# A change to a kernel

A Trainium2 kernel in raw Bass. Each change is traced through the code before it is run; then its result is given, and at the end why.

## The inputs

From the reference program:

~~~python
kernel_name = 'mk_conv_preact_d4_conv_nchw32_r4_dac04b'
~~~

The reference program's inputs, by name, type and shape:

~~~text
x: float32 [16, 32, 64, 64]
L0_conv_weight: float32 [32, 32, 3, 3]
L0_conv_bias: float32 [32]
L1_conv_weight_ih: float32 [96, 96]
L1_conv_bias_ih: float32 [96]
L1_conv_weight_hh: float32 [96, 32]
L1_conv_bias_hh: float32 [96]
L2_conv_w_real: float32 [32, 32, 16, 16]
L2_conv_w_imag: float32 [32, 32, 16, 16]
L3_conv_kernel_re: float32 [32, 32, 64, 33]
L3_conv_kernel_im: float32 [32, 32, 64, 33]
L3_conv_bias: float32 [32, 1, 1]
~~~

## The kernel

This version passes the check below. Parts that the changes do not touch are left out, as marked.

~~~python
import numpy as np
import concourse.bass as bass
from concourse import mybir
from contextlib import ExitStack
F32 = mybir.dt.float32
ALU = mybir.AluOpType
ACT = mybir.ActivationFunctionType
B, C, H, W = 16, 32, 64, 64
HM = 4
H4 = H // HM
P = HM * C
ROWS = H4 * W
KW = W // 2
NYQ = W // 2 + 1
PADK = NYQ + 1
MODES = 16
GB = 4
NG = B // GB
TILE = 2 * HM * B
XT = 2 * B
CHUNK_T = 16
CHUNK = CHUNK_T * XT
NCHUNK = 2 * H * 4 // CHUNK_T
PLANES = 3 * HM * B
EPS = 1e-5
WARM_X, WARM_CONV_NORM, WARM_SCAN_END, WARM_OPERAND, WARM_SQUARES, WARM_NORM = 6, 8, 8, 16, 8, 16
# ... lines 27 to 35 left out
    at = np.where(k < KW, 8 * (k // 8) + 2 * (k % 4) + (k // 4) % 2, KW)
# ... lines 37 to 52 left out
KEPT_COLS = dict(ident=P, ih=P, iw=2 * W)
FORWARD_COLS = dict(fw=4 * PADK, fh=2 * H)
def program(nc, x, conv_w, conv_b, scan_wi, scan_wh, scan_b, w2, w3, w9, out_b, group_d, const_d, out):
    ctx = ExitStack()
    with ctx:
        def sem(name):
            return ctx.enter_context(nc.semaphore(name))
        def sb(name, cols):
            return ctx.enter_context(nc.sbuf_tensor(name, [P, cols], F32))
# ... lines 62 to 72 left out
        psum = ctx.enter_context(nc.psum_tensor("psum", [P, 8, 512], F32))
        cm = {}
        for buf, widths in ((kept, KEPT_COLS), (forward_m, FORWARD_COLS)):
            at = 0
            for k, n in widths.items():
                cm[k] = buf[:, at:at + n]
                at += n
        at = [0]
        def sm(n):
            at[0] += n
            return small[:, at[0] - n:at[0]]
# ... lines 84 to 99 left out
        PADW = W + 2
        upper = [spec[:, i * H4 * PADW:(i + 1) * H4 * PADW] for i in range(2)]
        lower = [spec[:, (2 + i) * H4 * PADW:(3 + i) * H4 * PADW] for i in range(2)]
        HB = B * H4 // 2
        off = 4 * H4 * PADW
        def scan_buf():
            nonlocal off
            off += HB
            return spec[:, off - HB:off]
        state = [scan_buf() for _ in range(2)]
        upper_e = spec[:, off:off + 4 * HB]
        lower_e = spec[:, off + 4 * HB:off + 8 * HB]
        off += 8 * HB
        def edges_of(h, parity):
            at_ = (2 * parity + h) * HB
            return upper_e[:, at_:at_ + HB], lower_e[:, at_:at_ + HB]
        gr, gz, gn, pre1, pre2, keep, mix = [[scan_buf() for _ in range(2)] for _ in range(7)]
        bias_z = spec[:, off:off + 4 * C]
        columns = work[:, 0:B * ROWS]
# ... lines 119 to 150 left out
        cur_first = [sem(f"cur_first{h}") for h in range(2)]
        cur_in = [sem(f"cur_in{parity}") for parity in range(2)]
        state_ready = [sem(f"state_ready{h}") for h in range(2)]
        sedge_ready = [sem(f"sedge_ready{h}") for h in range(2)]
        h_sum = [sem(f"h_sum{h}") for h in range(2)]
        lower_ready = [sem(f"lower_ready{h}") for h in range(2)]
        r_sum, z_sum, n_sum = [[sem(f"{g}_sum{h}") for h in range(2)] for g in "rzn"]
        r_gate, z_gate, n_gate = [[sem(f"{g}_gate{h}") for h in range(2)] for g in "rzn"]
# ... lines 159 to 183 left out
        def steps_mean(n):
            return 1 + n + 2
        def steps_var(n):
            return steps_mean(n) + 3
        def steps_all(n):
            return steps_var(n) + 2
        KGN = steps_all(GB)
        EXTRA0 = steps_all(1) + steps_all(GB - 1) - KGN
        HALF_ADDED = 4 + 15 - 4
        L2_ADDED = 3 + 2 * HALF_ADDED
        STAT3 = 11
        ENERGY = 8.0 / (H * W) ** 2
        ds = bass.ds
        def images(j, n=GB):
            return image[:, ds(j * (GB * ROWS), n * ROWS)]
        def sc0_ready(j, u):
            return steps_all(1) if j is None and u == 0 else EXTRA0 + KGN * (1 if j is None else j + 1)
        def rows_of(buf, u):
            return buf[u % 2].rearrange("p (h w) -> p h w", w=PADW)[:, :, 1:1 + W]
        def source(j, u):
            return image[:, ds(j * (GB * ROWS) + u * ROWS, ROWS)].rearrange("p (h w) -> p h w", w=W)
        def to_cols(op, j, u, cols, *func, **kw_):
            dst = columns.rearrange("p (w b h) -> p w b h", b=B, h=H4)[:, cols, ds(j * GB + u, 1), :] \
                .rearrange("p w o h -> p (o h) w")
            src = image[:, ds(j * (GB * ROWS) + u * ROWS, ROWS)].rearrange("p (h w) -> p h w", w=W)[:, :, cols]
            return op(dst, src, *func, **kw_)
        def to_stage(copy, j, q, *func, rows_=slice(0, H4)):
            src = images(j)[:, q * 2 * ROWS:(q + 1) * 2 * ROWS].rearrange("p (b h w) -> p b h w", b=2, w=W)
            dst = stage[:, q * 2 * ROWS:(q + 1) * 2 * ROWS].rearrange("p (h b w) -> p b h w", b=2, w=W)
            return copy(dst[:, :, rows_], src[:, :, rows_], *func)
        def by_channel(copy, dst, n, *func):
            to = dst.rearrange("p (c m e) -> p m c e", m=P, e=2)[:, 16 * n:16 * n + 16]
            return copy(to, psum[:, n, :].rearrange("p (m c e) -> p m c e", m=16, e=2), *func)
        def to_by_h(copy, k, q, ri, *func):
            banks, chans = (2, 3) if k < 5 else (1, 2)
            at_ = (2 * k + 4) % 8
            src = psum[H * q:H * q + H, at_:at_ + banks, 0:4 * PADK * chans] \
                .rearrange("p n (c r m e) -> p n c r m e", c=chans, r=2, e=2)[:, :, :, ri]
            dst = by_h[H * ri:H * ri + H, :].rearrange("p (q m c e) -> p q m c e", q=2, c=C, e=2) \
                [:, q, :, 6 * k:6 * k + banks * chans].rearrange("p m (n c) e -> p n c m e", n=banks)
            return copy(dst, src, *func)
        def to_spectrum(copy, j, n, *func):
            if n < 8:
                g, t = n // 4, n % 4
                src = psum[:, n, :].rearrange("p (b r k) -> p b r k", b=GB, r=2)
                dst = spec[:, :].rearrange("p (g k t r b) -> p g t b r k", g=2, k=H, t=4, r=2)
                dst = dst[:, g, t, ds(j * GB, GB)]
            else:
                src = psum[:, 0, 0:2 * 16 * GB].rearrange("p (b r k) -> p b r k", b=GB, r=2)
                dst = spec9.rearrange("p (k r b) -> p b r k", k=16, r=2)[:, ds(j * GB, GB)]
            return copy(dst, src, *func)
        rstd_bank = psum[:, 5, 256:256 + B]
        def positive(multiply, slot, m, columns_, dev):
            src = columns_[C * m:C * m + C, :].rearrange("p (t r b) -> p t r b", r=2, b=B)
            dst = diag[slot][C * m:C * m + C, :].rearrange("p (t k q b) -> p t k q b", k=3, q=4, b=B)[:, :, 1:3, m, :]
            scale = dev[C * m:C * m + C, :].unsqueeze(1).unsqueeze(1).broadcast_to([C, CHUNK_T, 2, B])
            return multiply(dst, src, scale, ALU.mult)
        def negative(activation, slot, m):
            d = diag[slot][C * m:C * m + C, :].rearrange("p (t k q b) -> p t k q b", k=3, q=HM, b=B)
            return activation(d[:, :, 0, m, :], d[:, :, 2, m, :], ACT.Copy, scale=-1.0)
        def chunk(c):
            return spec[:, ds(c * CHUNK, CHUNK)]
        def low_result(t, m, half):
            return psum[C * t:C * t + C, 2 * half:2 * half + 2, :] \
                .rearrange("p n (k r q b) -> p (n k) r q b", k=4, r=2, q=4)[:, :, :, m, :]
        def low_copy(m, half):
            return l2_copy[C * m:C * m + C, half * CHUNK // 2:(half + 1) * CHUNK // 2] \
                .rearrange("p (k r b) -> p k r b", r=2, b=B)
        def add_low(add, t, m, half):
            res = low_copy(m, half) if t == 3 else low_result(t, m, half)
            low = spec[C * m:C * m + C, 2 * half * CHUNK:2 * (half + 1) * CHUNK] \
                .rearrange("p (k t r b) -> p k t r b", t=4, r=2, b=B)[:, :, t]
            return add(low, low, res, ALU.add)
        ON_POOL = [(3, m) for m in range(HM)]
        BY_ACT, BY_DVE = (0, 1, 3, 4, 6, 7), (2, 5)
        T_ORDER = (4, 6, 0, 2, 5, 7, 1, 3)
        def to_kw(copy, k, x_, ri, *func):
            src = psum[H * x_:H * x_ + H, 2 * k:2 * k + 2, :].rearrange("p n (o r h e) -> p (n o) r h e", o=4, r=2, e=2)[:, :, ri]
            dst = by_kw[H * ri:H * ri + H, :].rearrange("p (x h o e) -> p x o h e", x=2, o=C, e=2)[:, x_, 8 * k:8 * k + 8]
            return copy(dst, src, *func)
        block = ctx.enter_context(nc.Block())
        @block.sync
        def _(sp):
            for u in range(GB):
                sp.dma_start(image[:, u * ROWS:(u + 1) * ROWS], x[:, u * ROWS:(u + 1) * ROWS]).then_inc(x_first[u], 16)
            sp.wait_ge(conv_w_in, 16 * 6)
            for j in range(1, NG):
                sp.dma_start(images(j), x[:, j * GB * ROWS:(j + 1) * GB * ROWS]).then_inc(x_in[j], 16)
            sp.wait_ge(scan_zeroed, 1)
            sv = scan_m[:, :].rearrange("p (k m) -> p k m", m=P)
            for hi in range(HM):
                lo, up = max(0, hi - 1), min(HM, hi + 2)
                sp.dma_start(sv[C * hi:C * hi + C, 0:3, C * lo:C * up],
                             scan_wi[:, :, C * (lo - hi + 1):C * (up - hi + 1)]).then_inc(scan_w_in, 16)
                sp.dma_start(sv[C * hi:C * hi + C, 3:5, C * hi:C * hi + C], scan_wh[:, 0:2]).then_inc(scan_w_in, 16)
                sp.dma_start(sv[C * hi:C * hi + C, 6, C * hi:C * hi + C], scan_wh[:, 2]).then_inc(scan_w_in, 16)
            sp.dma_start(sv[P - C:P, 3:6, 0:C], scan_wi[:, :, 2 * C:3 * C]).then_inc(scan_w_in, 16)
            sp.dma_start(sv[0:C, 3:6, P - C:P], scan_wi[:, :, 0:C]).then_inc(scan_w_in, 16)
            sp.dma_start(kept[:, :], const_d[:, 0:sum(KEPT_COLS.values())]).then_inc(const_in, 16)
            sp.dma_start(forward_m, const_d[:, sum(KEPT_COLS.values()):]).then_inc(const_in, 16)
            SIDES = ((upper_e, slice(0, P // 2)), (lower_e, slice(P // 2, P)))
            def first_current(h):
                for e, q in SIDES:
                    sp.dma_start(e[q, 2 * HB + h * HB:2 * HB + (h + 1) * HB],
                                 columns[q, 2 * HB + h * HB:2 * HB + (h + 1) * HB]).then_inc(cur_first[h], 16)
            def current(w, parity):
                for e, q in SIDES:
                    sp.dma_start(e[q, parity * 2 * HB:(parity + 1) * 2 * HB],
                                 columns[q, ds(w * (2 * HB), 2 * HB)]).then_inc(cur_in[parity], 16)
            sp.wait_ge(pads_zeroed, 12)
            sp.wait_ge(columns_ready, B // 2)
            first_current(0)
            sp.wait_ge(columns_ready, B)
            sp.wait_ge(last_columns, 1)
            first_current(1)
            current(2, 0)
            with sp.Fori(0, (W - 4) // 2) as i:
                for k in range(2):
                    for h in range(2):
                        sp.wait_ge(z_sum[h], i * 2 + (k + 1))
                    current(i * 2 + (k + 3), (k + 1) % 2)
            for h in range(2):
                sp.wait_ge(z_sum[h], W - 3)
            current(W - 1, 1)
            sp.wait_ge(state_ready[0], W)
            sp.wait_ge(state_ready[1], W)
            sp.dma_start(w2_m, w2).then_inc(w2_in, 16)
            for i in range(4):
                sp.wait_ge(l2_done, i + 1)
                sp.dma_start(w3_m[i], w3[:, i * 1024:(i + 1) * 1024]).then_inc(w3_in[i], 16)
            sp.wait_ge(mix_done, 1)
            sp.dma_start(w3_m[0], w9).then_inc(w3_in[0], 16)
            with sp.Fori(1, NCHUNK // 4) as q:
                for i in range(4):
                    sp.wait_ge(mix_done, q * 4 + (i - 2))
                    slot = (i + 1) % 4
                    sp.dma_start(w3_m[slot], w3[:, ds(q * 4096 + i * 1024, 1024)]).then_inc(w3_in[slot], 16)
            with sp.Fori(0, NG - 1) as j:
                sp.wait_ge(image_done, j * 16 + 16)
                sp.dma_start(out[:, ds(j * (GB * ROWS), GB * ROWS)], images(j)).then_inc(stored, 16)
            last = (NG - 1) * GB * ROWS
            for i in range(4):
                sp.wait_ge(image_done, (NG - 1) * 16 + 4 * (i + 1))
                band = [t[:, last:last + GB * ROWS].rearrange("p (b i m) -> p b i m", b=GB, i=4)[:, :, i] for t in (out, image)]
                sp.dma_start(band[0], band[1]).then_inc(stored, 16)
            sp.wait_ge(stored, 16 * (NG + 3))
        @block.gpsimd
        def _(pool):
            pool.dma_start(group_m[:, :], group_d).then_inc(group_in, 16)
            for hm in range(HM):
                q = slice(C * hm, C * hm + C)
                pool.dma_start(bias_c[q, :], conv_b).then_inc(conv_b_in, 16)
            for hm in range(HM):
                q = slice(C * hm, C * hm + C)
                pool.dma_start(bias_o[q, :], out_b).then_inc(small_in, 16)
                pool.dma_start(bias_s[q, :], scan_b).then_inc(small_in, 16)
            nc.gpsimd.memset(scan_m[:, :], 0.0).then_inc(scan_zeroed, 1)
            def normalise_parts(j, u, first=False):
                pool.wait_ge(stat0, sc0_ready(None if first else j, u))
                if not (first and u < 2):
                    pool.wait_ge(conv_done, j * 8 + 2 * (u - 1))
                up, lo, x_ = rows_of(upper, u), rows_of(lower, u), source(j, u)
                parts = ((slice(P - C, P), up[P - C:P, 1:H4], x_[P - C:P, 0:H4 - 1]),
                         (slice(C, 2 * C), lo[C:2 * C], x_[C:2 * C]),
                         (slice(0, C), lo[0:C, 0:H4 - 1], x_[0:C, 1:H4]))
                for i, (q, to, of) in enumerate(parts):
                    before = 3 * (j * GB + u) + i
                    if before:
                        pool.wait_ge(norm_pool, before)
                    nc.gpsimd.tensor_scalar(to, of, sc0[q, u:u + 1], sh0[q, u:u + 1],
                                            ALU.mult, ALU.add).then_inc(norm_pool, 1)
            pool.wait_ge(scan_zeroed, 1)
            pool.wait_ge(pads_zeroed, 12)
            for u in range(GB):
                normalise_parts(0, u, True)
            for t in range(GB, B):
                normalise_parts(t // GB, t % GB)
            pool.wait_ge(norm_pool, 3 * B)
            def lower_edge(h, parity):
                return edges_of(h, parity)[1].rearrange("p (b h) -> p b h", h=H4)[0:C, :, 0:H4 - 1]
            def below(buf):
                return buf.rearrange("p (b h) -> p b h", h=H4)[0:C, :, 1:H4]
            def add_state(h, w):
                col = image[:, h * (B // 2 * ROWS):(h + 1) * (B // 2 * ROWS)] \
                    .rearrange("p (n w) -> p n w", w=W)[:, :, ds(w, 1)]
                nc.gpsimd.tensor_tensor(col, col, state[h].unsqueeze(2), ALU.add).then_inc(added[h], 1)
            def scan_step(h, w, parity):
                pool.wait_ge(keep_ready[h], w)
                pool.wait_ge(mix_ready[h], w)
                nc.gpsimd.tensor_tensor(lower_edge(h, parity), below(mix[h]), below(keep[h]),
                                        ALU.subtract).then_inc(lower_ready[h], 1)
                pool.wait_ge(state_ready[h], w + 1)
                add_state(h, w)
            for h in range(2):
                pool.wait_ge(state_ready[h], 1)
                nc.gpsimd.tensor_copy(lower_edge(h, 1), below(state[h])).then_inc(lower_ready[h], 1)
                add_state(h, 0)
            with pool.Fori(0, W // 2 - 1) as i:
                for k in range(2):
                    for h in range(2):
                        scan_step(h, i * 2 + (k + 1), k)
            for h in range(2):
                scan_step(h, W - 1, 0)
            pool.wait_ge(t_done, 8)
            to_stage(nc.gpsimd.tensor_copy, 1, 0).then_inc(staged[0], 1)
            with pool.Fori(2, NG) as j:
                pool.wait_ge(t_done, j * 8)
                for q in range(2):
                    to_stage(nc.gpsimd.tensor_copy, j, q).then_inc(staged[q], 1)
            pool.wait_ge(w_done, 6 * NG)
            for i in range(2):
                nc.gpsimd.memset(diag[i], 0.0).then_inc(diag_zeroed, 1)
            pool.wait_ge(diag_zeroed, 2)
            pool.wait_ge(h_act, 6 * NG)
            pool.wait_ge(h_dve, 3 * NG)
            pool.wait_ge(stat2, B + 9)
            for c in range(4):
                if c >= 2:
                    pool.wait_ge(l2_done, c - 1)
                positive(nc.gpsimd.tensor_tensor, c % 2, 3, chunk(c), rstd).then_inc(l2_pool, 1)
            for half in range(2):
                pool.wait_ge(l2_moved, HM * (half + 1))
                pool.wait_ge(sq_done, 2 * half + 3)
                for i, (t, m) in enumerate(ON_POOL):
                    pool.wait_ge(*((l2_pool_added, half * HM + i) if i or half else (l2_pool, 4)))
                    add_low(nc.gpsimd.tensor_tensor, t, m, half).then_inc(l2_pool_added, 1)
            pool.wait_ge(l2_pool_added, HM * 2)
            nc.gpsimd.memset(diag[2], 0.0).then_inc(diag_zeroed, 1)
            pool.wait_ge(sq_summed, 4)
            nc.gpsimd.memset(diag[3], 0.0).then_inc(diag_zeroed, 1)
            pool.wait_ge(diag_zeroed, 4)
            pool.wait_ge(l2_added, L2_ADDED)
            pool.wait_ge(stat3, STAT3)
            for s_ in range(5):
                if s_ == 4:
                    pool.wait_ge(mix_done, 1)
                positive(nc.gpsimd.tensor_tensor, s_ % 4, 3, spec9 if s_ == 4 else chunk(s_), rstd).then_inc(pos_pool, 1)
            with pool.Fori(1, NCHUNK // 4) as q:
                for i in range(4):
                    pool.wait_ge(mix_done, q * 4 + (i - 2))
                    positive(nc.gpsimd.tensor_tensor, (i + 1) % 4, 3, chunk(q * 4 + i), rstd).then_inc(pos_pool, 1)
            pool.wait_ge(y_moved, NCHUNK)
            pool.wait_ge(sym, 20)
            pool.wait_ge(pos_pool, NCHUNK + 1)
            with pool.Fori(2, NG) as j:
                pool.wait_ge(a_done, j * 8)
                nc.gpsimd.tensor_copy(ystage.rearrange("p (n b) -> p n b", b=GB),
                                      spec[:, :].rearrange("p (n b) -> p n b", b=B)[:, :, ds(j * GB, GB)]
                                      ).then_inc(ystaged, 1)
        @block.tensor
        def _(pe):
            mm = nc.tensor.matmul
            cv = conv_m[:, :].rearrange("p (k m) -> p k m", m=P)
            sv = scan_m[:, :].rearrange("p (k m) -> p k m", m=P)
            def keep_warm(n, data):
                for _ in range(n):
                    mm(psum[:, 4, 0:P], data, data, start=True, stop=True)
            def sum0_of(lo, n, need):
                pe.wait_ge(stat0, need)
                mm(psum[:, 7, 2 * lo:2 * (lo + n)], group_m[:, :], mv0[:, 2 * lo:2 * (lo + n)],
                   start=True, stop=True).then_inc(sum0, 1)
            def sum1_of(lo, n, need):
                pe.wait_ge(stat1, need)
                mm(psum[:, 6, 2 * lo:2 * (lo + n)], group_m[:, :], mv1[:, 2 * lo:2 * (lo + n)],
                   start=True, stop=True).then_inc(sum1, 1)
            def conv_group(j, first, last):
                for u in range(GB):
                    if u == 1 and not first:
                        sum1_of(0, GB, (j - 1) * KGN + steps_mean(GB))
                    if u == 3 and not last:
                        sum0_of(0, GB, (j + 1) * KGN + (EXTRA0 + steps_mean(GB)))
                    both = [b_[u % 2].rearrange("p (h w) -> p h w", w=PADW) for b_ in (upper, lower)]
                    pe.wait_ge(norm_act, j * (2 * GB) + 2 * (u + 1))
                    pe.wait_ge(norm_pool, j * (3 * GB) + 3 * (u + 1))
                    for half in range(2):
                        n = 2 * u + half
                        if not (first and n < 4):
                            pe.wait_ge(conv_added, j * 8 + (n - 3))
                        for kx in range(3):
                            for i, rows_ in enumerate(both):
                                o = slice(i * (P // 2), (i + 1) * (P // 2))
                                last_mm = mm(psum[o, n % 4, :], cv[:, kx, o], rows_[:, 8 * half:8 * half + 8, kx:kx + W],
                                             start=kx == 0, stop=kx == 2)
                        last_mm.then_inc(conv_done, 1)
                    if first and u == 0:
                        sum0_of(1, GB - 1, steps_all(1) + steps_mean(GB - 1))
            pe.wait_ge(group_in, 16)
            sum0_of(0, 1, steps_mean(1))
            pe.wait_ge(pads_zeroed, 12)
            keep_warm(WARM_X, upper_e[0:96, 0:HB])
            pe.wait_ge(conv_w_in, 16 * 6)
            conv_group(0, True, False)
            with pe.Fori(1, NG - 1) as j:
                conv_group(j, False, False)
            pe.wait_ge(const_in, 32)
            pe.wait_ge(bias_spread, 4)
            for g in range(4):
                for row in (C, 2 * C):
                    last = mm(psum[row:row + C, 5, P * g:P * g + P], bias_z[:, C * g:C * g + C], cm["ident"],
                              start=True, stop=True)
            last.then_inc(bias_turned, 1)
            conv_group(NG - 1, False, True)
# ... lines 486 to 489 left out
            HALVES = [slice(i * (P // 2), (i + 1) * (P // 2)) for i in range(2)]
            def from_state(h, w, g):
                if g == 0:
                    pe.wait_ge(state_ready[h], w)
                for o in HALVES:
                    mm(psum[o, 4 * h + g, 0:HB], sv[:, g, o], state[h], start=True, stop=False)
            def from_edges(h, g, parity, starts=False):
                for o, e in zip(HALVES, edges_of(h, parity)):
                    last = mm(psum[o, 4 * h + g, 0:HB], sv[:, 3 + g, o], e, start=starts, stop=True)
                return last
            def half_step(h, w, parity, nth):
                from_state(h, w, 0)
                from_state(h, w, 2)
                if nth is None:
                    pe.wait_ge(cur_first[h], 32)
                else:
                    pe.wait_ge(cur_in[parity], nth * 32)
                pe.wait_ge(sedge_ready[h], w)
                pe.wait_ge(lower_ready[h], w)
                from_edges(h, 0, parity).then_inc(r_sum[h], 1)
                from_edges(h, 3, parity, True).then_inc(h_sum[h], 1)
                from_edges(h, 2, parity).then_inc(n_sum[h], 1)
                from_state(h, w, 1)
                from_edges(h, 1, parity).then_inc(z_sum[h], 1)
            pe.wait_ge(scan_w_in, 16 * 14)
            pe.wait_ge(bias_written, 2)
# ... lines 516 to 598 left out
            def tiles(weights, planes, bank, done, starts=True):
                wt = weights.rearrange("p (t r o) -> p t r o", r=2, o=C)
                pl = planes.rearrange("p (t m) -> p t m", m=PLANES)
                for k in range(CHUNK_T // 4):
                    for r, from_, to in ((0, 64, 192), (1, 0, 128)):
                        for q in range(4):
                            o = psum[C * q:C * q + C, bank, TILE * k:TILE * k + TILE]
                            t = 4 * k + q
                            last = mm(o, wt[:, t, r, :], pl[:, t, from_:to], start=starts and k == 0 and r == 0,
                                      stop=r == 1, skip_group_check=True)
                last.then_inc(done, 1)
            def sum_squares(s_):
                pe.wait_ge(sq_done, s_ + 2 + s_ // 4)
                mm(psum[:, 6 + s_ // 4, :], group_m, squares[s_], start=s_ % 4 == 0, stop=s_ % 4 == 3
                   ).then_inc(sq_summed, 1)
# ... lines 614 to 629 left out
            keep_warm(WARM_NORM, cm["ident"])
            def mix(s_, slot, bank, weights_in, y_needed, starts=True):
                pe.wait_ge(w3_in[slot], weights_in)
                pe.wait_ge(pos_ready, s_ * 3 + 3)
                pe.wait_ge(pos_pool, s_ + 1)
                pe.wait_ge(neg_ready, s_ * 4 + 4)
                if y_needed is not None:
                    pe.wait_ge(y_moved, y_needed)
                tiles(w3_m[slot], diag[slot], bank, mix_done, starts)
            for i in range(4):
                mix(i, i, i, 16, None, starts=False)
            pe.wait_ge(stat3, STAT3)
            mix(4, 0, 4, 32, None)
            with pe.Fori(1, NCHUNK // 4) as q:
                for i in range(4):
                    mix(q * 4 + (i + 1), (i + 1) % 4, i, q * 16 + (16 if i < 3 else 32), q * 4 + (i - 3))
            ys = ystage.rearrange("p (g k r q b) -> p g k r q b", g=2, k=H, r=2, q=4)
            kh = by_kh.rearrange("p (o m e) -> p m o e", m=P, e=2)
# ... lines 648 to 654 left out
                    src = ys
                    pe.wait_ge(ystaged, j + 1)
                for i_, n in enumerate(T_ORDER if first else range(8)):
                    if first and i_ == 2:
                        pe.wait_ge(y_moved, NCHUNK)
                    if not first and n % 2 == 0:
                        pe.wait_ge(b_act, j * 8 + (n - 6))
                        pe.wait_ge(b_dve, j * 8 + (n - 6))
                    b, g = n // 2, n % 2
                    for i in range(4):
                        last = nc.tensor.transpose(psum[:, n, P * i:P * i + P], src[:, g, :, :, i, b], cm["ident"])
                    last.then_inc(a_done, 1)
            def back(j, first, last_group=False):
                pe.wait_ge(a_act, j * 6 + 6)
                pe.wait_ge(a_dve, j * 2 + 2)
                for n in range(8):
                    if not first:
                        pe.wait_ge(image_done, j * 16 + (2 * n - 14))
                    for i in range(4):
                        last = mm(psum[:, n, P * i:P * i + P], kh[:, :, 2 * n + i // 2, i % 2], cm["ih"],
                                  start=True, stop=True)
                    last.then_inc(b_done, 1)
                if not last_group:
                    back_transposes(j + 1, False)
                pe.wait_ge(b_act, j * 8 + 8)
                pe.wait_ge(b_dve, j * 8 + 8)
                for n in range(8):
                    if not last_group:
                        if n in BY_DVE:
                            pe.wait_ge(a_dve, j * 2 + (3 + BY_DVE.index(n)))
                        else:
                            pe.wait_ge(a_act, j * 6 + (7 + BY_ACT.index(n)))
                    for i in range(2):
                        for x_ in range(2):
                            at_ = 256 * i + 128 * x_
                            last = mm(psum[:, n, at_:at_ + 128], kwv[:, x_, n, i], cm["iw"], start=True, stop=True)
                    last.then_inc(c_done, 1)
            back_transposes(0, True)
            back(0, True)
            with pe.Fori(1, NG - 1) as j:
                back(j, False)
            back(NG - 1, False, True)
        @block.scalar
        def _(act):
            a = nc.scalar.activation
            def deviation(d, v_, lo, n, stat_sem, need, dev_sem):
                act.wait_ge(stat_sem, need)
                a(d[:, lo:lo + n], v_[:, lo:lo + n], ACT.Sqrt, bias=eps_c).then_inc(dev_sem, 1)
            def normalise(j, u, first=False):
                act.wait_ge(stat0, sc0_ready(None if first else j, u))
                if not (first and u < 2):
                    act.wait_ge(conv_done, j * 8 + 2 * (u - 1))
                up, lo, x_ = rows_of(upper, u), rows_of(lower, u), source(j, u)
                for to, of, q in ((up, x_, slice(0, P - C)), (lo, x_, slice(2 * C, P))):
                    a(to[q], of[q], ACT.Identity, scale=sc0[q, u:u + 1], bias=sh0[q, u:u + 1]).then_inc(norm_act, 1)
            def to_columns(j, images_):
                for u in images_:
                    to_cols(a, j, u, slice(0, W), ACT.Identity, scale=sc1[:, u:u + 1],
                            bias=sh1[:, u:u + 1]).then_inc(columns_ready, 1)
            def conv_group(j, first, last):
                for u in range(GB):
                    if u < GB - 1:
                        normalise(j, u + 1, first)
                    elif not last:
                        deviation(rstd_in0, var0, 0, GB, stat0, (j + 1) * KGN + (EXTRA0 + steps_var(GB)), dev0)
                        normalise(j + 1, 0)
                    if u == 1 and not first:
                        deviation(rstd_in1, var1, 0, GB, stat1, (j - 1) * KGN + steps_var(GB), dev1)
                    if u >= 2 and not first:
                        act.wait_ge(stat1, (j - 1) * KGN + KGN)
                        to_columns(j - 1, (2 * u - 4, 2 * u - 3))
            act.wait_ge(eps_set, 1)
            a(primed, eps_c, ACT.Sqrt).then_inc(table_in, 1)
            act.wait_ge(conv_zeroed, 1)
            cv = conv_m[:, :].rearrange("p (k m) -> p k m", m=P)
            for hi in range(HM):
                lo, up = max(0, hi - 1), min(HM, hi + 2)
                act.dma_start(cv[C * hi:C * hi + C, 0:3, C * lo:C * up],
                              conv_w[:, :, C * (lo - hi + 1):C * (up - hi + 1)]).then_inc(conv_w_in, 16)
            act.dma_start(cv[P - C:P, 0:3, 0:C], conv_w[:, :, 2 * C:3 * C]).then_inc(conv_w_in, 16)
            act.dma_start(cv[0:C, 0:3, P - C:P], conv_w[:, :, 0:C]).then_inc(conv_w_in, 16)
            deviation(rstd_in0, var0, 0, 1, stat0, steps_var(1), dev0)
            act.wait_ge(pads_zeroed, 12)
            normalise(0, 0, True)
            deviation(rstd_in0, var0, 1, GB - 1, stat0, steps_all(1) + steps_var(GB - 1), dev0)
            conv_group(0, True, False)
            with act.Fori(1, NG - 1) as j:
                conv_group(j, False, False)
            act.wait_ge(scan_zeroed, 1)
            act.wait_ge(bias_turned, 1)
            sv = scan_m[:, :].rearrange("p (k m) -> p k m", m=P)
            turned = psum[:, 5, 0:4 * P].rearrange("p (k m) -> p k m", m=P)
            for row, o in ((C, slice(P // 2, P)), (2 * C, slice(0, P // 2))):
                a(sv[row:row + C, 3:7, o], turned[row:row + C, :, o], ACT.Copy).then_inc(bias_written, 1)
            conv_group(NG - 1, False, True)
            before = (NG - 1) * KGN
            deviation(rstd_in1, var1, 0, GB - 1, stat1, before + steps_var(GB - 1), dev1)
            act.wait_ge(stat1, before + steps_all(GB - 1))
            to_columns(NG - 1, (0, 1))
            before += steps_all(GB - 1)
            deviation(rstd_in1, var1, GB - 1, 1, stat1, before + steps_var(1), dev1)
            to_columns(NG - 1, (2,))
            act.wait_ge(stat1, before + steps_all(1))
            to_cols(a, NG - 1, GB - 1, slice(0, W // 2), ACT.Identity, scale=sc1[:, GB - 1:GB],
                    bias=sh1[:, GB - 1:GB]).then_inc(columns_ready, 1)
            def state_edges(h, w, parity):
                act.wait_ge(state_ready[h], w + 1)
                s = state[h].rearrange("p (b h) -> p b h", h=H4)
                up = edges_of(h, parity)[0].rearrange("p (b h) -> p b h", h=H4)
                a(up[P - C:P, :, 1:H4], s[P - C:P, :, 0:H4 - 1], ACT.Copy).then_inc(sedge_ready[h], 1)
            def gates(h, w):
                act.wait_ge(r_sum[h], w)
                a(gr[h], psum[:, 4 * h, 0:HB], ACT.Sigmoid).then_inc(r_gate[h], 1)
                act.wait_ge(z_sum[h], w)
                a(gz[h], psum[:, 4 * h + 1, 0:HB], ACT.Sigmoid).then_inc(z_gate[h], 1)
            def candidate(h, w):
                act.wait_ge(pre_ready[h], w)
                a(gn[h], pre2[h], ACT.Tanh).then_inc(n_gate[h], 1)
            def scan_step(w, parity):
                gates(0, w)
                state_edges(1, w - 1, parity)
                candidate(0, w)
                gates(1, w)
                state_edges(0, w, 1 - parity)
                candidate(1, w)
            state_edges(0, 0, 1)
            scan_step(1, 1)
            scan_step(2, 0)
            scan_step(3, 1)
            with act.Fori(1, W // 4) as i:
                for k in range(4):
                    scan_step(i * 4 + k, k % 2)
            act.wait_ge(added[0], W)
            for i in range(2):
                to_stage(a, 0, 0, ACT.Copy, rows_=slice(8 * i, 8 * i + 8)).then_inc(staged[0], 1)
            act.wait_ge(added[1], W)
            def move_by_w(j):
                for i, n in enumerate(BY_ACT):
                    act.wait_ge(t_done, j * 8 + (n + 1))
                    by_channel(a, by_w, n, ACT.Copy).then_inc(t_act, 1)
            def forward(j, last_group=False):
                for k in range(6):
                    act.wait_ge(w_done, j * 6 + (k + 1))
                    for ri in range(2):
                        to_by_h(a, k, 0, ri, ACT.Copy).then_inc(w_act, 1)
                if not last_group:
                    move_by_w(j + 1)
                else:
                    a(primed, eps_c, ACT.Sqrt).then_inc(table_in, 1)
                for n in (0, 1, 2, 4, 6, 8):
                    act.wait_ge(h_done, j * 9 + (n + 1))
                    to_spectrum(a, j, n, ACT.Copy).then_inc(h_act, 1)
                    if last_group and n == 8:
                        act.wait_ge(stat2, B + 5)
                        a(rstd_in[:, 0:B], var[:, 0:B], ACT.Sqrt, bias=eps_c).then_inc(dev2, 1)
            move_by_w(0)
            act.wait_ge(t_done, 8)
            to_stage(a, 1, 1, ACT.Copy).then_inc(staged[1], 1)
            with act.Fori(0, NG - 1) as j:
                forward(j)
            forward(NG - 1, True)
            def square(s_):
                if s_ >= 6:
                    act.wait_ge(sq_summed, s_ - 1)
                buf = squares[s_]
                a(buf, chunk(s_ % 4), ACT.Square).then_inc(sq_done, 1)
                if s_ % 4 == 0:
                    act.wait_ge(sq_done, s_ + 1 + s_ // 4)
                    a(buf[0:C, 0:B], buf[0:C, 0:B], ACT.Copy, scale=0.5).then_inc(sq_done, 1)
            act.wait_ge(h_dve, 3 * NG)
            act.wait_ge(stat2, B + 9)
            for c in range(4):
                if c >= 2:
                    act.wait_ge(l2_done, c - 1)
                for m in range(HM):
                    act.wait_ge(*((l2_pos, 3 * c + m + 1) if m < 3 else (l2_pool, c + 1)))
                    negative(a, c % 2, m).then_inc(l2_neg, 1)
                square(c)
            for half in range(2):
                act.wait_ge(l2_done, 2 * half + 2)
                for m in range(HM):
                    a(low_copy(m, half), low_result(3, m, half), ACT.Copy).then_inc(l2_moved, 1)
            for half in range(2):
                act.wait_ge(l2_added, 3 + HALF_ADDED * (half + 1))
                act.wait_ge(l2_pool_added, HM * (half + 1))
                square(4 + 2 * half)
                square(5 + 2 * half)
            act.wait_ge(stat3, STAT3 - 3)
            a(rstd_in[:, 0:B], var[:, 0:B], ACT.Sqrt, bias=eps_c).then_inc(dev3, 1)
            def negatives(s_, slot):
                for m in range(HM):
                    act.wait_ge(*((pos_ready, s_ * 3 + (m + 1)) if m < 3 else (pos_pool, s_ + 1)))
                    negative(a, slot, m).then_inc(neg_ready, 1)
            def move_y(c, i, need):
                act.wait_ge(mix_done, need)
                a(chunk(c), psum[:, i, :], ACT.Copy).then_inc(y_moved, 1)
            def move_nyquist(t):
                src = psum[C * t:C * t + C, 4, :].rearrange("p (k r q b) -> p r q k b", k=4, r=2, q=4)
                dst = nyq[0:C, :].rearrange("p (r q k t b) -> p r q k t b", r=2, q=4, k=4, b=B)
                for ri in range(2):
                    a(dst[:, ri, :, :, t], src[:, ri], ACT.Copy).then_inc(nyq_moved, 1)
            def full(q, with_nyquist=False):
                for i in range(4):
                    if with_nyquist:
                        move_nyquist(i)
                    negatives(q * 4 + (i + 1), (i + 1) % 4)
                    if i == 0:
                        move_y(q * 4 - 1, 3, q * 4 + 1)
                    else:
                        move_y(q * 4 + (i - 1), i - 1, q * 4 + (i + 1))
            for i in range(4):
                negatives(i, i)
                if i > 0:
                    move_y(i - 1, i - 1, i)
            act.wait_ge(mix_done, 1)
            negatives(4, 0)
            with act.Fori(1, NCHUNK // 8 - 1) as q:
                full(q)
            full(NCHUNK // 8 - 1, with_nyquist=True)
            with act.Fori(NCHUNK // 8, NCHUNK // 4) as q:
                full(q)
            move_y(NCHUNK - 1, 3, NCHUNK + 1)
            def move_transposes(j, order):
                for i, n in enumerate(order):
                    if i in BY_ACT:
                        act.wait_ge(a_done, j * 8 + (i + 1))
                        by_channel(a, by_kh, n, ACT.Copy).then_inc(a_act, 1)
            def move_kh(j):
                for k in range(4):
                    act.wait_ge(b_done, j * 8 + (2 * k + 2))
                    for ri in range(2):
                        to_kw(a, k, 0, ri, ACT.Copy).then_inc(b_act, 1)
            yv = ystage.rearrange("p (n b) -> p n b", b=GB)
            sv_ = spec[:, :].rearrange("p (n b) -> p n b", b=B)
            move_transposes(0, T_ORDER)
            a(yv[:, 0:512], sv_[:, 0:512, GB:2 * GB], ACT.Copy).then_inc(ystaged, 1)
            with act.Fori(0, NG - 1) as j:
                move_kh(j)
# ... lines 893 to 895 left out
        def _(dve):
            v = nc.vector
            def chain(norm, lo, n, base):
# ... lines 899 to 904 left out
                def step(ins):
                    count[0] += 1
                    ins.then_inc(stat_sem, 1)
                def settle():
                    dve.wait_ge(stat_sem, base + count[0])
                def to_mean(halves):
                    dve.wait_ge(half_sem, halves)
                    step(v.memset(q, 0.0))
                    for u in range(lo, lo + n):
                        step(v.bn_aggr(mv_[:, 2 * u:2 * u + 2], bnv[:, 12 * u:12 * u + 12]))
                    settle()
                    step(v.tensor_tensor(q, m[:, :, 0], m[:, :, 0], ALU.mult))
                    settle()
                    step(v.tensor_tensor(m[:, :, 1], m[:, :, 1], q, ALU.add))
                    assert count[0] == steps_mean(n)
                def to_var(sums):
                    dve.wait_ge(sum_sem, sums)
                    step(v.tensor_copy(gs_[:, 2 * lo:2 * (lo + n)], psum[:, bank, 2 * lo:2 * (lo + n)]))
                    settle()
                    step(v.tensor_tensor(q, g[:, :, 0], g[:, :, 0], ALU.mult))
                    settle()
                    step(v.tensor_tensor(var_[:, cols], g[:, :, 1], q, ALU.subtract))
                    assert count[0] == steps_var(n)
                def to_scale(devs):
                    dve.wait_ge(dev_sem, devs)
                    step(v.reciprocal(scale[:, cols], dev_in[:, cols]))
                    settle()
                    step(v.scalar_tensor_tensor(out=shifted[:, cols], in0=g[:, :, 0], scalar=-1.0, in1=scale[:, cols],
                                                op0=ALU.mult, op1=ALU.mult))
                    settle()
                    assert count[0] == steps_all(n)
# ... lines 936 to 938 left out
            def half_stats(bnv, half_sem, j, u, halves=(0, 1)):
                for k in [2 * u + half for half in halves]:
                    at_ = 6 * (k % 8)
                    v.bn_stats(bnv[:, at_:at_ + 6],
                               image[:, ds(j * (GB * ROWS) + 512 * k, 512)]).then_inc(half_sem, 1)
            def add_conv(j, u, halves=(0, 1)):
                for half in halves:
                    dve.wait_ge(conv_done, j * 8 + (2 * u + half + 1))
                    part = image[:, ds(j * (GB * ROWS) + (2 * u + half) * 512, 512)]
                    v.scalar_tensor_tensor(out=part, in0=psum[:, (2 * u + half) % 4, :], scalar=bias_c[:, 0:1],
                                           in1=part, op0=ALU.add, op1=ALU.add).then_inc(conv_added, 1)
# ... lines 950 to 981 left out
            for i in range(2):
                for buf in (upper[i], lower[i]):
                    sides = buf.rearrange("p (h w) -> p h w", w=PADW)[:, :, 0:PADW:PADW - 1]
                    v.memset(sides, 0.0).then_inc(pads_zeroed, 1)
                v.memset(upper[i][P - C:P, 1:1 + W], 0.0).then_inc(pads_zeroed, 1)
                v.memset(lower[i][0:C, (H4 - 1) * PADW + 1:H4 * PADW - 1], 0.0).then_inc(pads_zeroed, 1)
                v.memset(upper_e[96 * i:96 + 32 * i], 1.0 - i).then_inc(pads_zeroed, 1)
                v.memset(lower_e[C * i:C * i + C], float(i)).then_inc(pads_zeroed, 1)
# ... lines 990 to 1031 left out
            for h in range(2):
                if h == 1:
                    dve.wait_ge(columns_ready, B)
                v.tensor_copy(state[h], columns[:, h * HB:h * HB + HB]).then_inc(state_ready[h], 1)
            def new_state(h, w):
                dve.wait_ge(h_sum[h], w)
# ... lines 1038 to 1042 left out
                dve.wait_ge(z_gate[h], w)
                dve.wait_ge(lower_ready[h], w)
                v.scalar_tensor_tensor(out=keep[h], in0=gz[h], scalar=1.0, in1=columns[:, ds(w * (2 * HB) + h * HB, HB)],
                                       op0=ALU.subtract, op1=ALU.mult).then_inc(keep_ready[h], 1)
                dve.wait_ge(n_gate[h], w)
                v.tensor_tensor(mix[h], gn[h], gz[h], ALU.mult).then_inc(mix_ready[h], 1)
                dve.wait_ge(mix_ready[h], w)
                dve.wait_ge(keep_ready[h], w)
                dve.wait_ge(added[h], w)
                dve.wait_ge(sedge_ready[h], w)
                v.tensor_tensor(state[h], mix[h], keep[h], ALU.subtract).then_inc(state_ready[h], 1)
            with dve.Fori(0, (W - 1) // 3) as i:
                for k in range(3):
# ... lines 1056 to 1061 left out
            def step2(ins):
                n2[0] += 1
                ins.then_inc(stat2, 1)
            def settle2():
                dve.wait_ge(stat2, n2[0])
            m16 = mv.rearrange("p (b k) -> p b k", k=2)
            g16 = gs.rearrange("p (b k) -> p b k", k=2)
            def mean_of_all():
                dve.wait_ge(half2, 32)
                for b in range(B):
                    step2(v.bn_aggr(mv[:, 2 * b:2 * b + 2], bn[:, 12 * b:12 * b + 12]))
                settle2()
                step2(v.tensor_tensor(sq, m16[:, :, 0], m16[:, :, 0], ALU.mult))
                settle2()
                step2(v.tensor_tensor(m16[:, :, 1], m16[:, :, 1], sq, ALU.add))
                assert n2[0] == B + 2
            def variance_of_all():
                dve.wait_ge(sum2, 1)
                step2(v.tensor_copy(gs, psum[:, 1, 0:2 * B]))
                settle2()
                step2(v.tensor_tensor(sq, g16[:, :, 0], g16[:, :, 0], ALU.mult))
                settle2()
                step2(v.tensor_tensor(var, g16[:, :, 1], sq, ALU.subtract))
                assert n2[0] == B + 5
            def move_by_w(j):
                for n in BY_DVE:
                    dve.wait_ge(t_done, j * 8 + (n + 1))
                    by_channel(v.tensor_copy, by_w, n).then_inc(t_dve, 1)
# ... lines 1090 to 1119 left out
            dc = spec[0:C, 0:B]
            step2(v.tensor_tensor(dc, dc, shift[0:C, :], ALU.subtract))
            settle2()
            assert n2[0] == B + 9
# ... lines 1124 to 1154 left out
            def step3(ins):
                n3[0] += 1
                ins.then_inc(stat3, 1)
            def settle3():
                dve.wait_ge(stat3, n3[0])
# ... lines 1160 to 1167 left out
            settle3()
            step3(v.tensor_tensor(energy, energy, sq, ALU.subtract))
            settle3()
            dve.wait_ge(sq_summed, 8)
# ... lines 1172 to 1182 left out
            def positives(s_, slot, columns_, need):
                if need is not None:
                    dve.wait_ge(mix_done, need)
                for m in range(3):
                    positive(v.tensor_tensor, slot, m, columns_, rstd_bank).then_inc(pos_ready, 1)
            def full(q):
                for i in range(4):
                    positives(None, (i + 1) % 4, chunk(q * 4 + i), q * 4 + (i - 2))
            def symmetrise(ri, half_b, before):
# ... lines 1192 to 1195 left out
                back_ = slice(H - 1, 0, -1)
                mirror = ALU.add if ri == 0 else ALU.subtract
                v.tensor_tensor(ts[:, 1:H], y0[:, 1:H], y0[:, back_], mirror).then_inc(sym, 1)
                v.tensor_tensor(ts[:, 0:1], y0[:, 0:1], y0[:, 0:1], mirror).then_inc(sym, 1)
                dve.wait_ge(sym, before + 2)
                v.tensor_tensor(ts, ts, n32, ALU.subtract if ri == 0 else ALU.add).then_inc(sym, 1)
                dve.wait_ge(sym, before + 3)
                v.tensor_tensor(y0[:, 1:H], ts[:, 1:H], n32[:, back_], ALU.add).then_inc(sym, 1)
# ... lines 1204 to 1217 left out
            def move_transposes(j, order):
                for i, n in enumerate(order):
                    if i in BY_DVE:
                        dve.wait_ge(a_done, j * 8 + (i + 1))
                        by_channel(v.tensor_copy, by_kh, n).then_inc(a_dve, 1)
            def move_kh(j):
                for k in range(4):
                    dve.wait_ge(b_done, j * 8 + (2 * k + 2))
                    for ri in range(2):
                        to_kw(v.tensor_copy, k, 1, ri).then_inc(b_dve, 1)
            def add_result(j):
                for n in range(8):
                    dve.wait_ge(c_done, j * 8 + (n + 1))
                    for i in range(2):
                        part = images(j).rearrange("p (b h w) -> p h b w", b=GB, w=W)[:, 2 * n + i]
                        res = psum[:, n, 256 * i:256 * i + 256].rearrange("p (b w) -> p b w", b=GB)
                        v.scalar_tensor_tensor(out=part, in0=res, scalar=bias_o[:, 0:1], in1=part,
                                               op0=ALU.add, op1=ALU.add).then_inc(image_done, 1)
# ... lines 1236 to 1246 left out
def kernel(x, L0_conv_weight, L0_conv_bias, L1_conv_weight_ih, L1_conv_bias_ih, L1_conv_weight_hh,
# ... lines 1248 to 1250 left out
    def rows(a, n=P):
        return np.ascontiguousarray(a).reshape(n, -1)
    x_l = rows(np.asarray(x).reshape(B, C, H4, HM, W).transpose(3, 1, 0, 2, 4))
    conv_w = np.ascontiguousarray(np.asarray(L0_conv_weight)[:, :, ::-1].transpose(1, 3, 2, 0)).reshape(C, 3, 3 * C)
    wi = np.ascontiguousarray(np.asarray(L1_conv_weight_ih).reshape(3, C, 3, C)[:, :, ::-1].transpose(3, 0, 2, 1)).reshape(C, 3, 3 * C)
# ... lines 1256 to 1269 left out
    args = [nc.dram_tensor(f"{n}_dram", a.shape, F32, kind="ExternalInput").ap() for n, a in arrays.items()]
    args.append(nc.dram_tensor("out_dram", [P, B * ROWS], F32, kind="ExternalOutput").ap())
    program(nc, *args)
    r = run_bass_kernel_spmd(nc, [{f"{n}_dram": a for n, a in arrays.items()}], core_ids=[0])
    y = r.results[0]["out_dram"].reshape(HM, C, B, H4, W)
    return np.ascontiguousarray(y.transpose(2, 1, 3, 0, 4)).reshape(B, C, H, W)
~~~

## The check

Each version is built for the chip and then run in the instruction-level simulator with its race detector on. The run must end, and the outputs must be finite and agree with the reference within bounds. A version can fail by a data race, a semaphore race, a deadlock, NaN or inf, wrong values, a read of memory that it has not written, or a refusal by the build. The simulator fills memory that was never written with NaN and refuses most reads of bytes that still belong to an earlier tile. The race detector takes semaphore waits and drains, with what follows from them, as order. Queue order serves between TensorE's matmuls and transposes, except in the row-tile case below; on another engine it does not order a compute instruction's write after an earlier compute instruction's read, whatever the distance. It also counts as data races, when nothing orders them, two engines on one PSUM bank and 32-partition quadrant, reads included; two matmuls from different row tiles of one tiling mode into one bank and quadrant; and two Pool instructions in which different Q7 cores both read or both write the same 16 partitions, the cores being counted from each operand's start partition. A wait on an engine's compute instruction covers its earlier compute instructions. Most reads of SBUF or PSUM bytes last written under another tensor's name are refused, padding included.

## Change 1, to the kernel above

~~~diff
--- before.py
+++ after.py
@@ -361,6 +361,10 @@
             pool.wait_ge(norm_pool, 3 * B)
             def lower_edge(h, parity):
                 return edges_of(h, parity)[1].rearrange("p (b h) -> p b h", h=H4)[0:C, :, 0:H4 - 1]
+            def upper_edge(h, parity):
+                return edges_of(h, parity)[0].rearrange("p (b h) -> p b h", h=H4)[P - C:P, :, 1:H4]
+            def above(buf):
+                return buf.rearrange("p (b h) -> p b h", h=H4)[P - C:P, :, 0:H4 - 1]
             def below(buf):
                 return buf.rearrange("p (b h) -> p b h", h=H4)[0:C, :, 1:H4]
             def add_state(h, w):
@@ -372,11 +376,18 @@
                 pool.wait_ge(mix_ready[h], w)
                 nc.gpsimd.tensor_tensor(lower_edge(h, parity), below(mix[h]), below(keep[h]),
                                         ALU.subtract).then_inc(lower_ready[h], 1)
+                pool.wait_ge(lower_ready[h], w + 1)
+                nc.gpsimd.tensor_tensor(upper_edge(h, parity), above(mix[h]), above(keep[h]),
+                                        ALU.subtract).then_inc(sedge_ready[h], 1)
+                pool.wait_ge(sedge_ready[h], w + 1)
                 pool.wait_ge(state_ready[h], w + 1)
                 add_state(h, w)
             for h in range(2):
                 pool.wait_ge(state_ready[h], 1)
                 nc.gpsimd.tensor_copy(lower_edge(h, 1), below(state[h])).then_inc(lower_ready[h], 1)
+                pool.wait_ge(lower_ready[h], 1)
+                nc.gpsimd.tensor_copy(upper_edge(h, 1), above(state[h])).then_inc(sedge_ready[h], 1)
+                pool.wait_ge(sedge_ready[h], 1)
                 add_state(h, 0)
             with pool.Fori(0, W // 2 - 1) as i:
                 for k in range(2):
@@ -757,11 +768,6 @@
             act.wait_ge(stat1, before + steps_all(1))
             to_cols(a, NG - 1, GB - 1, slice(0, W // 2), ACT.Identity, scale=sc1[:, GB - 1:GB],
                     bias=sh1[:, GB - 1:GB]).then_inc(columns_ready, 1)
-            def state_edges(h, w, parity):
-                act.wait_ge(state_ready[h], w + 1)
-                s = state[h].rearrange("p (b h) -> p b h", h=H4)
-                up = edges_of(h, parity)[0].rearrange("p (b h) -> p b h", h=H4)
-                a(up[P - C:P, :, 1:H4], s[P - C:P, :, 0:H4 - 1], ACT.Copy).then_inc(sedge_ready[h], 1)
             def gates(h, w):
                 act.wait_ge(r_sum[h], w)
                 a(gr[h], psum[:, 4 * h, 0:HB], ACT.Sigmoid).then_inc(r_gate[h], 1)
@@ -770,20 +776,16 @@
             def candidate(h, w):
                 act.wait_ge(pre_ready[h], w)
                 a(gn[h], pre2[h], ACT.Tanh).then_inc(n_gate[h], 1)
-            def scan_step(w, parity):
-                gates(0, w)
-                state_edges(1, w - 1, parity)
-                candidate(0, w)
-                gates(1, w)
-                state_edges(0, w, 1 - parity)
-                candidate(1, w)
-            state_edges(0, 0, 1)
-            scan_step(1, 1)
-            scan_step(2, 0)
-            scan_step(3, 1)
+            def scan_step(w):
+                for h in range(2):
+                    gates(h, w)
+                    candidate(h, w)
+            scan_step(1)
+            scan_step(2)
+            scan_step(3)
             with act.Fori(1, W // 4) as i:
                 for k in range(4):
-                    scan_step(i * 4 + k, k % 2)
+                    scan_step(i * 4 + k)
             act.wait_ge(added[0], W)
             for i in range(2):
                 to_stage(a, 0, 0, ACT.Copy, rows_=slice(8 * i, 8 * i + 8)).then_inc(staged[0], 1)
~~~

### Trace

1. The diff, hunk by hunk.
- Hunk 1: adds `upper_edge(h, parity)`, partitions 96..127, rows 1..15 of the `upper_e` slot, and `above(buf)`, partitions 96..127, rows 0..14.
- Hunk 2: Pool's `scan_step` gains a subtract of `above(mix[h])`, `above(keep[h])` into `upper_edge(h, parity)` that increments `sedge_ready[h]`, between two new self-waits. The prologue gains a copy `above(state[h])` into `upper_edge(h, 1)` with the same waits.
- Hunk 3: removes ScalarE's `state_edges`, with its wait `state_ready[h] >= w + 1` and its increment of `sedge_ready[h]`.
- Hunk 4: ScalarE's `scan_step(w)` is now `gates(h, w)`, `candidate(h, w)` for h = 0, 1.

2. Shapes and legality. HB = 16·16/2 = 128, so each buffer views as [p, 8, 16], and both new views are [32, 8, 15] fp32 in SBUF. Output and inputs all start at partition 96, so cores counted from each operand's start match. No PSUM operand reaches Pool, and no space is added.

3. Values and parity. The old copy took `state[h]` after step w, and VectorE forms it by `v.tensor_tensor(state[h], mix[h], keep[h], ALU.subtract)`. The new instruction computes the same difference on the same shifted rows. Does the parity match? Old: `state_edges(0, w, 1 - parity)` with parity = w % 2 gives slot 0 for w = 1 and slot 1 for w = 2; `state_edges(1, w - 1, parity)` gives state 0 to slot 1, state 1 to slot 0. New: `scan_step(h, i * 2 + (k + 1), k)` gives w = 1 slot 0, w = 2 slot 1, w = 31 slot 0, w = 62 slot 1, w = 63 slot 0, and the prologue slot 1. These agree. Row 0 of each image stays as set by `v.memset(upper_e[96 * i:96 + 32 * i], 1.0 - i)`, which is 0.0 on 96..127 for i = 1.

4. Counts of `sedge_ready[h]`. The prologue makes 1, step w makes w + 1, step 63 makes 64. TensorE's `pe.wait_ge(sedge_ready[h], w)` needs the write of step w − 1: w = 1 takes the prologue, w = 63 takes step 62. Before the change h = 1 ended at 63 and h = 0 at 64; now both end at 64, and no printed wait of TensorE or VectorE depends on the final value. Pool is the only incrementer, and each increment is followed by a self-wait. The extra write at w = 63 lands in `spec` and is followed by `pool.wait_ge(sedge_ready[h], w + 1)` and `add_state`, so `added[h] >= W` covers it.

5. Reads of `mix[h]` and `keep[h]` after their writes. `pool.wait_ge(keep_ready[h], w)` and `pool.wait_ge(mix_ready[h], w)` precede both subtracts. Closed.

6. Overwrite of `keep[h]` after the new read. The writer in `new_state(h, w)` is `v.scalar_tensor_tensor(out=keep[h], ...)`, over all 128 partitions. The printed waits in front are `h_sum[h] >= w`, `z_gate[h] >= w`, `lower_ready[h] >= w`. The last one covers only the lower subtract of step w − 1; the upper subtract comes after it on Pool. The `dve.wait_ge(sedge_ready[h], w)` stands later, before the state write. Is the read of `above(keep[h])` at step w − 1 then unordered with the write at step w? Follow `h_sum`: `half_step` runs `pe.wait_ge(sedge_ready[h], w)` and afterwards `from_edges(h, 3, parity, True).then_inc(h_sum[h], 1)`. For w = 2: Pool's upper subtract of step 1 brings `sedge_ready` to 2, TensorE passes its wait, `h_sum` reaches 2, VectorE passes `dve.wait_ge(h_sum[h], w)`, then writes `keep` and later `mix`. For w = 63 the value 63 comes from step 62. The check counts what follows from waits as order, so this chain closes both buffers. The calls of `half_step` are left out; the counts here use its printed body.

7. Overwrite of `state[h]` after the prologue's read. `dve.wait_ge(sedge_ready[h], w)` at w = 1 precedes the state write. The copy itself follows `pool.wait_ge(state_ready[h], 1)`.

8. Overwrite of the `upper_e` slot after TensorE's read. Step w writes the slot that TensorE reads at w + 1 and last read at w − 1, through `from_edges(h, g, parity)` for g = 0, 3, 2, 1, the last incrementing `z_sum[h]` to w − 1. Pool waits on `keep_ready[h] >= w`, which follows `z_gate[h] >= w`, which follows `act.wait_ge(z_sum[h], w)`. A wait on TensorE's instruction covers its earlier ones. For w = 2, slot 1, read at step 1, is thereby free. The warm-up read `upper_e[0:96, 0:HB]` stays below partition 96. The DMAs of `current` write `upper_e` on partitions 0..63 only, disjoint from 96..127.

9. First write against the memset. Pool passes `pool.wait_ge(pads_zeroed, 12)` long before the prologue, so the zero fill of partitions 96..127 is ordered ahead.

10. Pool neighbours. The Trainium skill, GPSIMD Engine Reference, states that consecutive Pool instructions are not a barrier between Q7 cores. The lower subtract starts at partition 0 and the upper one at 96; `pool.wait_ge(lower_ready[h], w + 1)` separates them. `add_state` reads `state[h]` on all partitions from 0, so partitions 96..127 fall to cores 6 and 7, while the prologue copy counts them as cores 0 and 1. Two reads by different cores would be a race; `pool.wait_ge(sedge_ready[h], 1)` stands between them. In the loop `sedge_ready[h] >= w + 1` does the same. The next call's upper subtract touches `mix`, `keep` and `upper_e`; the possibly unfinished `add_state` touches `image` and `state`. For the prologue, the h = 1 upper copy reads `state[1]` and waits on `lower_ready[1]`, which covers `add_state(0, 0)`.

11. Waits removed from ScalarE. `state_ready[h] >= w + 1` ordered later ScalarE writes. `gr[h]` at w follows `r_sum[h] >= w`, which follows `pe.wait_ge(state_ready[h], w)` in `from_state`, so VectorE's earlier reads of step w − 1 are covered; `gz[h]` likewise by `z_sum`. `gn[h]` follows `pre_ready[h] >= w`, a VectorE increment after its `mix` read of step w − 1. Lines 1038 to 1042 are left out. ScalarE's PSUM reads of banks 4h and 4h + 1 keep their waits, and TensorE's next writes follow `state_ready[h] >= w + 1`, downstream of `z_gate` and `n_gate`. After the loop, `act.wait_ge(added[h], W)` implies `state_ready[h] >= 64`.

12. Deadlock. Pool at (h, w) needs `mix_ready[h] >= w`, which needs TensorE at (h, w), which needs Pool at (h, w − 1). ScalarE's gate order per h is unchanged. VectorE's `sedge_ready[h] >= w` was met one step earlier. Pool at (0, w) waits for `state_ready[0] >= w + 1`, needing `added[0] >= w`, issued at (0, w − 1). No cycle forms.

13. Weighing. Parity, values and counts agree, and no fault was found. The riskiest new access is Pool's read of `above(keep[h])` against VectorE's next write of `keep[h]`, closed by `pe.wait_ge(sedge_ready[h], w)` ahead of the `h_sum[h]` increment that `new_state` waits on. The Q7-core hazard is closed by the new self-waits. The version is expected to pass.

Verdict before the run: it passes the check (chance of passing: 85 in 100).

### Result

The version passed the check. It also gave the right result on a Trainium2 chip.

## Why change 1 passed

A near version failed with a data race:

~~~text
RaceCondition: Serialization hazard (Pool instruction with Q7 core 0 reading SBUF partitions 96-111 then Pool instruction with Q7 core 6 reading SBUF partitions 96-111): the earlier instruction is Pool instruction #69 and engine Pool is only synchronized with Pool instructions through #68 when the current instruction issues; two Q7 cores both reading, or both writing, the same 16 SBUF partitions at the same time can corrupt data and hang the Pool engine (seen on trn2 hardware). Make the Pool engine wait for the earlier instruction's completion before it issues the current one.
Earlier instruction:
[cut]
~~~

From that version to this one:

~~~diff
--- before.py
+++ after.py
@@ -380,4 +380,5 @@
                 nc.gpsimd.tensor_tensor(upper_edge(h, parity), above(mix[h]), above(keep[h]),
                                         ALU.subtract).then_inc(sedge_ready[h], 1)
+                pool.wait_ge(sedge_ready[h], w + 1)
                 pool.wait_ge(state_ready[h], w + 1)
                 add_state(h, w)
@@ -387,4 +388,5 @@
                 pool.wait_ge(lower_ready[h], 1)
                 nc.gpsimd.tensor_copy(upper_edge(h, 1), above(state[h])).then_inc(sedge_ready[h], 1)
+                pool.wait_ge(sedge_ready[h], 1)
                 add_state(h, 0)
             with pool.Fori(0, W // 2 - 1) as i:
~~~

The change moves the upper-edge write from ScalarE to Pool, which places an instruction starting at partition 96 directly before `add_state`, which starts at partition 0. The rule, given by the message, is that two Q7 cores must not read, or write, the same 16 partitions at once, with cores counted, as the check states, from each operand's start partition.

In the prologue, `tensor_copy(upper_edge(h, 1), above(state[h]))` reads partitions 96-111 with core 0. `add_state(h, 0)` reads the same partitions of `state[h]` and `image` with core 6. That matches the message's cores 0 and 6 on partitions 96-111. The pair is likely this one, since it is met first; the message is cut before the instruction. `pool.wait_ge(sedge_ready[h], 1)` makes Pool wait for the copy to complete.

In the loop the same partitions are read by the subtract of `above(mix[h])`, `above(keep[h])` and then by `add_state`. The existing `state_ready[h] >= w + 1` follows only `sedge_ready[h] >= w` on VectorE, one step short, so `pool.wait_ge(sedge_ready[h], w + 1)` is needed. Removing only that wait was not run.

Before the change, Pool's `lower_edge` write started at partition 0, as `add_state` does, so the same cores served the same partitions.

The trace in hindsight. Step 10 decided it: cores 0 and 1 against 6 and 7 on partitions 96..127, closed by the two self-waits. Step 10 sets aside the unfinished `add_state` by buffer names, although the hazard goes by partitions; what orders it is `pool.wait_ge(lower_ready[h], w + 1)`, which covers earlier Pool instructions. Steps 6, 8 and 12 rested on the left-out calls of `half_step`. Step 11's order for `gr[h]` and `gn[h]` rested on the left-out lines 1038 to 1042 of `new_state`. The pass settles these orders for the race detector; the chip run shows a correct result.

To carry over. When a Pool instruction on a partition slice with a nonzero start is added beside Pool instructions starting at partition 0, count cores from each start and check for a completion wait or a drain between any two in which different cores both read, or both write, the same 16 partitions, whichever tensors they use.
